# A change to a kernel

A Trainium2 kernel in Tile for eight cores. Each change is traced through the code before it is run; then its result is given, and at the end why.

## The inputs

From the reference program:

~~~python
kernel_name = 'mk_seq_postln_d1_jaxref_r4_790da4'
~~~

The reference program's inputs, by name, type and shape, before any split over the cores:

~~~text
L0_attn_x: bfloat16 [2, 2048, 256]
L0_attn_norm_w: bfloat16 [256]
L0_attn_norm_b: bfloat16 [256]
L0_attn_in_proj_w: bfloat16 [1024, 256]
L0_attn_conv_w: bfloat16 [512, 1, 4]
L0_attn_conv_b: bfloat16 [512]
L0_attn_x_proj_w: bfloat16 [33, 512]
L0_attn_dt_w: bfloat16 [512, 1]
L0_attn_dt_b: bfloat16 [512]
L0_attn_A_log: bfloat16 [512, 16]
L0_attn_D_skip: bfloat16 [512]
L0_attn_out_proj_w: bfloat16 [256, 512]
L0_ffn_router_w: bfloat16 [256, 8]
L0_ffn_router_b: bfloat16 [8]
L0_ffn_w1: bfloat16 [8, 256, 1024]
L0_ffn_b1: bfloat16 [8, 1024]
L0_ffn_w2: bfloat16 [8, 1024, 256]
L0_ffn_b2: bfloat16 [8, 256]
~~~

## The kernel

This version passes the check below.

~~~python
import numpy as np
import ml_dtypes
from concourse import mybir
import concourse.bass as bass
F = mybir.dt.float32
B = mybir.dt.bfloat16
A = mybir.ActivationFunctionType
O = mybir.AluOpType
ALL = [list(range(8))]
NP = 4
T = 128
CAP = 640
NE = 8
def input_shard_spec():
    return {}
def _consts():
    ident = np.eye(128, dtype=np.float32)
    tri = np.triu(np.ones((128, 128), np.float32))
    red = np.zeros((128, 8, 192), np.float32)
    for i in range(8):
        for dd in range(8):
            red[dd * 16:dd * 16 + 16, i, 64 + 8 * i + dd] = 1
    ind = np.zeros((128, 4, 128), np.float32)
    for q in range(4):
        ind[q, q, :] = 1
    ones = np.ones((128, 128), np.float32)
    one32 = np.zeros((128, 128), np.float32)
    one32[32] = 1
    c = np.concatenate([ident, 2 * ident, tri, ones, red.reshape(128, -1), ind.reshape(128, -1), one32], 1)
    return c.astype(ml_dtypes.bfloat16)
def _percore():
    t = np.zeros((8, 128, 160), np.float32)
    for r in range(8):
        t[r, :, 0] = 1.0 if r > 0 else 0.0
        for q in range(r):
            t[r, q, 32:160] = 1.0
    return t.astype(ml_dtypes.bfloat16)
def kernel(tc, ins, outs):
    nc = tc.nc
    v, s, g, pe = nc.vector, nc.scalar, nc.gpsimd, nc.tensor
    I = {k[3:] if k.startswith("L0_") else k: a[tuple(slice(None) for _ in a.shape)] for k, a in ins.items()}
    pid = nc.sync.partition_id()
    cdram = nc.inline_tensor(_consts(), name="ctab")
    pdram = nc.inline_tensor(_percore(), name="ptab")
    from contextlib import ExitStack
    with ExitStack() as st:
        cp = st.enter_context(tc.sbuf_pool(name="const", bufs=1))
        wk = st.enter_context(tc.sbuf_pool(name="work", bufs=2))
        sc = st.enter_context(tc.sbuf_pool(name="scan", bufs=3))
        pc3 = st.enter_context(tc.sbuf_pool(name="piece", bufs=4))
        tp = st.enter_context(tc.sbuf_pool(name="tmp", bufs=1))
        ps_gen = st.enter_context(tc.psum_pool(name="psg", bufs=6))
        ps_y = st.enter_context(tc.psum_pool(name="psy", bufs=1))
        ps_o = st.enter_context(tc.psum_pool(name="pso", bufs=1))
        with tc.manual_schedule(engines={mybir.EngineType.Activation}):
            _body(tc, nc, I, outs, pid, cdram, pdram, cp, wk, sc, pc3, tp, ps_gen, ps_y, ps_o)
def _body(tc, nc, I, outs, pid, cdram, pdram, cp, wk, sc, pc3, tp, ps_gen, ps_y, ps_o):
    v, s, g, pe = nc.vector, nc.scalar, nc.gpsimd, nc.tensor
    def setE():
        s.preload_act_table_set("natural_log_exp_and_others")
    def setG():
        s.preload_act_table_set("gelu_and_others")
    setE()
    xf = I["attn_x"].flatten_outer_dims()
    xv = xf.rearrange("(p r t) d -> p r t d", p=NP, r=8)
    ct = cp.tile([128, 4 * 128 + 1536 + 512 + 128], B, name="ct")
    ident, ident2, tri, ones = (ct[:, k * 128:(k + 1) * 128] for k in range(4))
    red = ct[:, 512:2048].rearrange("p (i c) -> p i c", i=8)
    ind = ct[:, 2048:2560].rearrange("p (q c) -> p q c", q=4)
    one32 = ct[:, 2560:2688]
    x_sb = cp.tile([128, NP, 256], B, name="x_sb")
    xh_sb = cp.tile([NP * 3, 256], B, name="xh_sb")
    vb = cp.tile([128, 16], B, name="vb")
    cw_b = cp.tile([128, 4, 4], B, name="cw_b")
    cbr = cp.tile([1, 512], B, name="cbr")
    dtr = cp.tile([1, 2, 512], B, name="dtr")
    al_b = cp.tile([128, 4, 2], B, name="al_b")
    pt = cp.tile([128, 160], B, name="pt")
    wi_n = wk.tile([128, 8, 256], B, name="wi_n", tag="oa", bufs=1)
    xw_n = wk.tile([33, 512], B, name="xw_n", tag="dl")
    wo_n = [wk.tile([128, 4, 128], B, name="wo_n", tag="hs", bufs=6) for _ in range(2)]
    wiv = I["attn_in_proj_w"].rearrange("(a p) d -> p a d", p=128)
    nc.scalar.dma_start(ct[:, :128], cdram[:, :128])
    nc.scalar.dma_start(wi_n[:, :4], wiv[:, :4])
    nc.sync.dma_start(x_sb[:, 0, :], xv[0, bass.ds(pid, 1), :, :].rearrange("o t d -> t (o d)"))
    nc.scalar.dma_start(vb[:, 0:2], I["attn_norm_w"].rearrange("(k p) -> p k", p=128))
    nc.scalar.dma_start(vb[:, 2:4], I["attn_norm_b"].rearrange("(k p) -> p k", p=128))
    nc.scalar.dma_start(cw_b[:], I["attn_conv_w"].rearrange("(a p) o k -> p a (o k)", p=128))
    prev = (pid + 7) % 8
    nc.sync.dma_start(xh_sb[0:3, :], xv[0, bass.ds(prev, 1), 125:128, :].rearrange("o t d -> (o t) d"))
    for p in range(1, NP):
        nc.sync.dma_start(xh_sb[3 * p:3 * p + 3, :], xf[bass.ds(pid * 128 + (p * 1024 - 3), 3), :])
    nc.sync.dma_start(x_sb[:, 1:, :], xv[1:, bass.ds(pid, 1), :, :].rearrange("p o t d -> t (p o) d"))
    nc.sync.dma_start(pt[:], pdram[bass.ds(pid, 1), :, :].rearrange("o p c -> p (o c)"))
    nc.scalar.dma_start(ct[:, 128:512], cdram[:, 128:512])
    nc.scalar.dma_start(wi_n[:, 4:], wiv[:, 4:])
    nc.scalar.dma_start(cbr[:], I["attn_conv_b"].rearrange("(o c) -> o c", o=1))
    nc.scalar.dma_start(xw_n[:], I["attn_x_proj_w"])
    g.dma_start(dtr[:, 0, :], I["attn_dt_w"].rearrange("c o -> o c"))
    g.dma_start(dtr[:, 1, :], I["attn_dt_b"].rearrange("(o c) -> o c", o=1))
    g.dma_start(vb[:, 4:8], I["attn_D_skip"].rearrange("(k p) -> p k", p=128))
    al = I["attn_A_log"].rearrange("(a s b d) n -> s (d n) a b", a=4, s=8, b=2)
    for b in range(2):
        nc.sync.dma_start(al_b[:, :, b], al[bass.ds(pid, 1), :, :, b].rearrange("o p a -> p (o a)"))
    nc.sync.dma_start(ct[:, 512:2048], cdram[:, 512:2048])
    g.dma_start(ct[:, 2048:], cdram[:, 2048:])
    for b in range(2):
        g.dma_start(wo_n[b][:], I["attn_out_proj_w"][b * 128:(b + 1) * 128, :].rearrange("p (a c) -> p a c", a=4))
    rw = cp.tile([128, 2, NE], B, name="rw")
    g.dma_start(rw[:], I["ffn_router_w"].rearrange("(k p) e -> p k e", p=128))
    rb = cp.tile([1, NE], B, name="rb")
    g.dma_start(rb[:], I["ffn_router_b"].rearrange("(o e) -> o e", o=1))
    bb = cp.tile([128, 2048], B, name="bb")
    g.memset(bb[:], 0.0)
    b1 = bb[:].rearrange("q (e h m) -> q e h m", e=NE, h=2)
    b2 = bb[:].rearrange("q (e d) -> q e d", e=NE)
    g.dma_start(b1[0:4], I["ffn_b1"].rearrange("e (h q m) -> q e h m", h=2, q=4))
    g.dma_start(b2[32:33], I["ffn_b2"].rearrange("(o e) d -> o e d", o=1))
    w1 = cp.tile([128, NE, 2, 1024], B, name="w1")
    w2 = cp.tile([128, NE, 8, 256], B, name="w2")
    pmask = pt[:, 0:1]
    ltsel = pt[:8, 32:160]
    def load_weights(c):
        e, w = 2 * (c % 4), c // 4
        if w == 0:
            nc.scalar.dma_start(w1[:, e:e + 2].rearrange("p e k h -> p (e k) h"),
                                I["ffn_w1"][e:e + 2].rearrange("e (k p) h -> p (e k) h", p=128))
        else:
            nc.scalar.dma_start(w2[:, e:e + 2].rearrange("p e q d -> p (e q) d"),
                                I["ffn_w2"][e:e + 2].rearrange("e (q p) d -> p (e q) d", p=128))
    eps = cp.tile([128, 1], F, name="eps")
    v.memset(eps[:], 1e-5)
    def tr_ps(shape):
        return ps_gen.tile(shape, B, name="g")
    def layer_stats(dst, src, P):
        st6 = wk.tile([P, 6], F, name="st6")
        v.bn_stats(st6[:], src)
        v.bn_aggr(dst, st6[:])
    mv = cp.tile([128, NP + 1, 2], F, name="mv")
    rs = cp.tile([128, NP + 1], F, name="rs")
    v.memset(mv[:], 1.0)
    layer_stats(mv[:, 0, :], x_sb[:, 0, :], 128)
    layer_stats(mv[:NP * 3, NP, :], xh_sb[:], NP * 3)
    s.activation(rs[:, 0:1], mv[:, 0, 1:2], A.Ln, bias=eps[:])
    s.activation(rs[:, 0:1], rs[:, 0:1], A.Exp, scale=-0.5)
    for p in range(1, NP):
        layer_stats(mv[:, p, :], x_sb[:, p, :], 128)
    s.activation(rs[:, 1:], mv[:, 1:, 1], A.Ln, bias=eps[:])
    s.activation(rs[:, 1:], rs[:, 1:], A.Exp, scale=-0.5)
    vf = cp.tile([128, 4], F, name="vf")
    v.tensor_copy(vf[:], vb[:, 0:4])
    nw, nb = vf[:, 0:2], vf[:, 2:4]
    xnh = cp.tile([NP * 3, 256], B, name="xnh")
    hT = cp.tile([128, 2, NP * 3], B, name="hT")
    def halo():
        v.tensor_scalar(xnh[:], xh_sb[:], mv[:NP * 3, NP, 0:1], rs[:NP * 3, NP:NP + 1], O.subtract, O.mult)
        ph = tr_ps([128, 2, 16])
        for k in range(2):
            pe.transpose(ph[:, k, :NP * 3], xnh[:, k * 128:(k + 1) * 128], ident[:NP * 3, :NP * 3])
        for k in range(2):
            v.tensor_scalar(hT[:, k, :], ph[:, k, :NP * 3], nw[:, k:k + 1], nb[:, k:k + 1], O.mult, O.add)
        for p in (0, 2):
            v.tensor_tensor(hT[:, :, 3 * p:3 * p + 3], hT[:, :, 3 * p:3 * p + 3], pmask[:, :, None].broadcast_to([128, 2, 3]), O.mult)
    PIECE = [dict() for _ in range(NP)]
    def preA(p):
        d = PIECE[p]
        xn = wk.tile([128, 256], B, name="xn")
        v.tensor_scalar(xn[:], x_sb[:, p, :], mv[:, p, 0:1], rs[:, p:p + 1], O.subtract, O.mult)
        pw = tr_ps([128, 2, 128])
        for k in range(2):
            pe.transpose(pw[:, k, :], xn[:, k * 128:(k + 1) * 128], ident)
        xT = wk.tile([128, 2, 131], B, name="xT")
        for k in range(2):
            s.activation(xT[:, k, 3:131], pw[:, k, :], A.Identity, bias=nb[:, k:k + 1], scale=nw[:, k:k + 1])
        yield
        v.tensor_copy(xT[:, :, 0:3], hT[:, :, 3 * p:3 * p + 3])
        xi = wk.tile([128, 4, 131], B, name="xi")
        for a2 in range(2):
            pi = ps_gen.tile([128, 2, 131], F, name="g")
            for b in range(2):
                a = 2 * a2 + b
                for k in range(2):
                    pe.matmul(pi[:, b], wiT[:, k, a * 128:(a + 1) * 128], xT[:, k], start=(b == 0 and k == 0), stop=(b == 1 and k == 1))
            s.activation(xi[:, 2 * a2:2 * a2 + 2], pi[:], A.Copy)
        yield
        pcv = ps_gen.tile([128, 4, 128], F, name="g")
        for a in range(4):
            pe.matmul(pcv[:, a], cbr[:, a * 128:(a + 1) * 128], ones[0:1, :], start=a == 0, stop=False)
            for k in range(4):
                pe.matmul(pcv[:, a], diag[:, 4 * a + k, :], xi[:, a, k:k + 128], start=False, stop=(a == 3 and k == 3))
        th = wk.tile([128, 4, 128], B, name="th")
        s.activation(th[:], pcv[:], A.Tanh)
        xc = wk.tile([128, 4, 128], B, name="xc")
        v.scalar_tensor_tensor(xc[:], th[:], 1.0, pcv[:], O.add, O.mult)
        yield
        pz = ps_gen.tile([128, 4, 128], F, name="g")
        for a in range(4):
            for k in range(2):
                pe.matmul(pz[:, a], wiT[:, k, 512 + a * 128:512 + (a + 1) * 128], xT[:, k, 3:131], start=(a == 0 and k == 0), stop=(a == 3 and k == 1))
        thz = wk.tile([128, 4, 128], B, name="thz", tag="th")
        s.activation(thz[:], pz[:], A.Tanh)
        sz = pc3.tile([128, 4, 128], B, name="sz")
        v.scalar_tensor_tensor(sz[:], thz[:], 1.0, pz[:], O.add, O.mult)
        yield
        px0 = ps_gen.tile([1, 128], F, name="g")
        for a in range(4):
            pe.matmul(px0[:], xwT[:, a, 0:1], xc[:, a], start=a == 0, stop=a == 3)
        xr = wk.tile([1, 128], B, name="xr")
        v.tensor_copy(xr[:], px0[:])
        bc = wk.tile([128, 2, 128], B, name="bc")
        pb = ps_gen.tile([128, 2, 128], F, name="g")
        for w in range(2):
            for a in range(4):
                pe.matmul(pb[:, w], wx[:, a, w, :], xc[:, a], start=(w == 0 and a == 0), stop=(w == 1 and a == 3))
        v.tensor_copy(bc[:], pb[:])
        d.update(xc=xc, xr=xr, bc=bc, sz=sz)
    early = [preA(0), preA(1)]
    setG()
    next(early[0])
    halo()
    next(early[1])
    wiT = cp.tile([128, 2, 1024], B, name="wiT")
    for hh in range(2):
        for k in range(2):
            pw = tr_ps([128, 4, 128])
            for a in range(4):
                pe.transpose(pw[:, a, :], wi_n[:, hh * 4 + a, k * 128:(k + 1) * 128], ident)
            v.tensor_scalar(wiT[:, k, hh * 512:(hh + 1) * 512], pw[:].rearrange("p a c -> p (a c)"), 1.0 if hh == 0 else 0.5, None, O.mult)
    v.tensor_scalar(cw_b[:], cw_b[:], 0.5, None, O.mult)
    diag = cp.tile([128, 16, 128], B, name="diag")
    v.tensor_tensor(diag[:], ident[:, None, :].broadcast_to([128, 16, 128]),
                    cw_b[:].rearrange("p a k -> p (a k)")[:, :, None].broadcast_to([128, 16, 128]), O.mult)
    v.tensor_scalar(cbr[:], cbr[:], 0.5, None, O.mult)
    xwT = cp.tile([128, 4, 33], B, name="xwT")
    px = tr_ps([128, 4, 64])
    for a in range(4):
        pe.transpose(px[:, a, :33], xw_n[:, a * 128:(a + 1) * 128], ident[:33, :33])
    v.tensor_copy(xwT[:], px[:, :, :33])
    wx = cp.tile([128, 4, 2, 128], B, name="wx")
    for q in range(2):
        for a in range(4):
            g.tensor_copy(wx[:, a, q, :].rearrange("p (d n) -> p d n", d=8),
                          xwT[:, a, None, 1 + 16 * q:17 + 16 * q].broadcast_to([128, 8, 16]))
    An = cp.tile([128, 8], F, name="An")
    woT = cp.tile([128, 4, 256], B, name="woT")
    def late_prep():
        s.activation(An[:], al_b[:].rearrange("p a b -> p (a b)"), A.Exp)
        v.tensor_scalar(An[:], An[:], -1.0, None, O.mult)
        for b in range(2):
            pw = tr_ps([128, 4, 128])
            for a in range(4):
                pe.transpose(pw[:, a, :], wo_n[b][:, a, :], ident)
            v.tensor_copy(woT[:, :, b * 128:(b + 1) * 128], pw[:])
    def preB(p):
        d = PIECE[p]
        xc, xr, bc = d["xc"], d["xr"], d["bc"]
        pv = ps_gen.tile([128, 4, 128], F, name="g")
        for a in range(4):
            pe.matmul(pv[:, a], dtr[:, 0, a * 128:(a + 1) * 128], xr[:], start=a == 0, stop=False)
            pe.matmul(pv[:, a], dtr[:, 1, a * 128:(a + 1) * 128], ones[0:1, :], start=False, stop=a == 3)
        ex = wk.tile([128, 4, 128], F, name="ex", bufs=1)
        s.activation(ex[:], pv[:], A.Abs)
        s.activation(ex[:], ex[:], A.Exp, scale=-1.0)
        s.activation(ex[:], ex[:], A.Ln, bias=1.0)
        dl = wk.tile([128, 4, 128], B, name="dl")
        v.scalar_tensor_tensor(dl[:], pv[:], 0.0, ex[:], O.max, O.add)
        dxs = wk.tile([128, 4, 128], B, name="dxs")
        v.tensor_tensor(dxs[:], dl[:], xc[:], O.mult)
        bca = pc3.tile([128, 8, 2, 128], B, name="bca", bufs=3)
        dla = pc3.tile([64, 8, 128], B, name="dla", bufs=2)
        dxa = pc3.tile([64, 8, 128], B, name="dxa", bufs=2)
        with tc.collective(replica_groups=ALL, shared_outs=[bca[:], dla[:], dxa[:]], sems=3) as cc:
            i0 = cc.remote_dma_broadcast_einops(bca[:].rearrange("p r q t -> p r (q t)"), bc[:].rearrange("p q t -> p (q t)"),
                                                remote_sem=cc.sems[0], repeat="R p f -> S p R f")
            pat = dict(rearrange="R (S j) a f -> S (a j) R f", sizes={"S": 8, "j": 16})
            i1 = cc.remote_dma_broadcast_einops(dla[:], dl[:], remote_sem=cc.sems[1], **pat)
            i2 = cc.remote_dma_broadcast_einops(dxa[:], dxs[:], remote_sem=cc.sems[2], **pat)
            cc.wait_inc(cc.sems[0], i0, acquire=[bca[:]])
            cc.wait_inc(cc.sems[1], i1, acquire=[dla[:]])
            cc.wait_inc(cc.sems[2], i2, acquire=[dxa[:]])
        xcD = pc3.tile([128, 4, 128], B, name="xcD")
        g.tensor_tensor(xcD[:], xc[:], vb[:, 4:8, None].broadcast_to([128, 4, 128]), O.mult)
        d.update(bca=bca, dla=dla, dxa=dxa, xcD=xcD)
    def scanE(p):
        d = PIECE[p]
        d["da"], d["b"] = [], []
        for i in range(8):
            dx = sc.tile([128, 8, 128], B, name="dx")
            nc.sync.dma_start(dx[:].rearrange("p r t -> p (r t)"),
                              d["dxa"][8 * i:8 * i + 8].rearrange("p r t -> p (r t)")[:, None].broadcast_to([8, 16, 1024]))
            da = sc.tile([128, 1024], B, name="da", bufs=8)
            nc.sync.dma_start(da[:], d["dla"][8 * i:8 * i + 8].rearrange("p r t -> p (r t)")[:, None].broadcast_to([8, 16, 1024]))
            s.activation(da[:], da[:], A.Exp, scale=An[:, i:i + 1])
            if p < 2 and i % 2 == 0:
                load_weights(4 * p + i // 2)
            b = sc.tile([128, 1024], B, name="b")
            eng = g if i % 8 != 7 else v
            eng.tensor_tensor(b[:].rearrange("p (r t) -> p r t", r=8), dx[:], d["bca"][:, :, 0, :], O.mult)
            d["da"].append(da)
            d["b"].append(b)
    hlast = [None] * 8
    def scanD(p):
        d = PIECE[p]
        py = ps_y.tile([128, 8, 64], F, name="py")
        for i in range(8):
            h_ = sc.tile([128, 1024], B, name="h", bufs=2)
            v.tensor_tensor_scan(h_[:], d["da"][i][:], d["b"][i][:], 0.0 if p % 2 == 0 else hlast[i], O.mult, O.add)
            if p % 2 == 0:
                hlast[i] = cp.tile([128, 1], F, name=f"hl{p}_{i}")[:]
                g.tensor_copy(hlast[i], h_[:, 1023:1024])
            hc = sc.tile([128, 8, 128], B, name="hc", bufs=2)
            v.tensor_tensor(hc[:], h_[:].rearrange("p (r t) -> p r t", r=8), d["bca"][:, :, 1, :], O.mult)
            for h in range(2):
                pe.matmul(py[:], red[:, i, 64 - 64 * h:192 - 64 * h], hc[:, :, 64 * h:64 * h + 64], start=(i == 0 and h == 0), stop=(i == 7 and h == 1))
        d["py"] = py
    cnts = []
    def post1(p):
        d = PIECE[p]
        ysb = wk.tile([128, 8, 64], B, name="ysb", bufs=1)
        s.activation(ysb[:], d["py"][:], A.Copy)
        ya = wk.tile([128, 8, 64], B, name="ya", bufs=1)
        with tc.collective(replica_groups=ALL, shared_outs=[ya[:]], sems=1) as cc:
            (r0,) = cc.sems
            inc = cc.remote_dma_broadcast_einops(
                ya[:], ysb[:], remote_sem=r0, rearrange="R (c j) S t -> S (R j) c t", sizes={"j": 16})
            cc.wait_inc(r0, inc, acquire=[ya[:]])
        gt = wk.tile([128, 4, 128], B, name="gt")
        for h in range(2):
            v.tensor_tensor(gt[:, :, 64 * h:64 * h + 64], ya[:, 4 * h:4 * h + 4, :], d["xcD"][:, :, 64 * h:64 * h + 64], O.add)
        v.tensor_tensor(gt[:], gt[:], d["sz"][:], O.mult)
        pa = ps_gen.tile([128, 256], F, name="g")
        pe.matmul(pa[:], ident2, x_sb[:, p, :], start=True, stop=False)
        for a in range(4):
            pe.matmul(pa[:], gt[:, a, :], woT[:, a, :], start=False, stop=a == 3)
        mvp = wk.tile([128, 2], F, name="mvp")
        layer_stats(mvp[:], pa[:], 128)
        r1 = wk.tile([128, 1], F, name="r1")
        s.activation(r1[:], mvp[:, 1:2], A.Ln, bias=eps[:])
        s.activation(r1[:], r1[:], A.Exp, scale=-0.5)
        x1 = wk.tile([128, 256], B, name="x1")
        v.tensor_scalar(x1[:], pa[:], mvp[:, 0:1], r1[:], O.subtract, O.mult)
        pw = tr_ps([128, 2, 128])
        for k in range(2):
            pe.transpose(pw[:, k, :], x1[:, k * 128:(k + 1) * 128], ident)
        x1T = wk.tile([128, 2, 128], B, name="x1T")
        v.tensor_copy(x1T[:], pw[:])
        pl_ = ps_gen.tile([128, NE], F, name="g")
        pe.matmul(pl_[:], ones[0:1, :], rb[:], start=True, stop=False)
        for k in range(2):
            pe.matmul(pl_[:], x1T[:, k, :], rw[:, k, :], start=False, stop=k == 1)
        lg = wk.tile([128, NE], F, name="lg")
        v.tensor_copy(lg[:], pl_[:])
        m8 = wk.tile([128, 8], F, name="m8")
        v.max(m8[:], lg[:])
        mk = wk.tile([128, NE], B, name="mk")
        v.tensor_scalar(mk[:], lg[:], m8[:, 1:2], None, O.is_ge)
        pcn = ps_gen.tile([1, NE], F, name="g")
        pe.matmul(pcn[:], ones[:, 0:1], mk[:], start=True, stop=True)
        cn = wk.tile([1, NE], B, name="cn")
        v.tensor_copy(cn[:], pcn[:])
        ca = cp.tile([8, NE], B, name=f"ca{p}")
        with tc.collective(replica_groups=ALL, shared_outs=[ca[:]], sems=1) as cc:
            (r0,) = cc.sems
            inc = cc.remote_dma_broadcast_einops(ca[:], cn[:], remote_sem=r0, repeat="R o e -> S (R o) e")
            cc.wait_inc(r0, inc, acquire=[ca[:]])
        cnts.append(ca)
        nm = wk.tile([128, 1], F, name="nm")
        v.tensor_scalar(nm[:], m8[:, 0:1], -1.0, None, O.mult)
        sm = wk.tile([128, 1], F, name="sm")
        ge = wk.tile([128, NE], F, name="ge")
        s.activation(ge[:], lg[:], A.Exp, bias=nm[:], accum_out=sm[:])
        rc = wk.tile([128, 1], F, name="rc")
        v.reciprocal(rc[:], sm[:])
        gm = wk.tile([128, NE], F, name="gm")
        v.scalar_tensor_tensor(gm[:], ge[:], rc[:], mk[:], O.mult, O.mult)
        pp = ps_gen.tile([128, NE], F, name="g")
        pe.matmul(pp[:], tri, mk[:], start=True, stop=False)
        for q in range(p):
            pe.matmul(pp[:], ones[:8, :], cnts[q][:], start=False, stop=False)
        pe.matmul(pp[:], ltsel, ca[:], start=False, stop=True)
        w = wk.tile([128, NE], F, name="w")
        v.scalar_tensor_tensor(w[:], pp[:], CAP + 0.5, gm[:], O.is_lt, O.mult)
        d.update(x1=x1, x1T=x1T, w=w)
    def moeG(p):
        d = PIECE[p]
        d["hs"] = []
        for e in range(NE):
            for h in range(2):
                phh = ps_gen.tile([128, 4, 128], F, name="g")
                pe.matmul(phh[:], b1[:, e, h, :], ind, start=True, stop=False)
                for q in range(4):
                    for k in range(2):
                        c = (h * 4 + q) * 128
                        pe.matmul(phh[:, q, :], w1[:, e, k, c:c + 128], d["x1T"][:, k, :], start=False, stop=(q == 3 and k == 1))
                hs = wk.tile([128, 4, 128], B, name="hs", bufs=6)
                s.activation(hs[:], phh[:], A.Gelu)
                d["hs"].append(hs)
    def moeE(p):
        d = PIECE[p]
        acc = wk.tile([128, 256], F, name="acc")
        for e in range(NE):
            po = ps_o.tile([128, 256], F, name="po")
            pe.matmul(po[:], one32, b2[:, e, :], start=True, stop=False)
            for h in range(2):
                for q in range(4):
                    pe.matmul(po[:], d["hs"][2 * e + h][:, q, :], w2[:, e, h * 4 + q, :], start=False, stop=(h == 1 and q == 3))
            v.scalar_tensor_tensor(acc[:], po[:], d["w"][:, e:e + 1], d["x1"][:] if e == 0 else acc[:], O.mult, O.add)
        mv2 = wk.tile([128, 2], F, name="mv2")
        layer_stats(mv2[:], acc[:], 128)
        r2 = wk.tile([128, 1], F, name="r2")
        s.activation(r2[:], mv2[:, 1:2], A.Ln, bias=eps[:])
        s.activation(r2[:], r2[:], A.Exp, scale=-0.5)
        ot = wk.tile([128, 256], B, name="ot")
        v.tensor_scalar(ot[:], acc[:], mv2[:, 0:1], r2[:], O.subtract, O.mult)
        oa = wk.tile([128, 8, 256], B, name="oa", bufs=1)
        with tc.collective(replica_groups=ALL, shared_outs=[oa[:]], sems=1) as cc:
            (r0,) = cc.sems
            inc = cc.remote_dma_broadcast_einops(oa[:], ot[:], remote_sem=r0, repeat="R p f -> S p R f")
            cc.wait_inc(r0, inc, acquire=[oa[:]])
        of = outs[0][:, :, :].flatten_outer_dims().rearrange("(p r t) d -> p t r d", p=NP, r=8)
        nc.sync.dma_start(of[p], oa[:])
    def lock(*gens):
        gens = list(gens)
        while gens:
            gens = [q for q in gens if next(q, 0) is None]
    lock(*early)
    setE()
    preB(0)
    preB(1)
    late_prep()
    scanE(0)
    setG()
    lock(preA(2), preA(3))
    setE()
    preB(2)
    preB(3)
    scanD(0)
    scanE(1)
    scanD(1)
    post1(0)
    setG()
    moeG(0)
    setE()
    scanE(2)
    moeE(0)
    scanD(2)
    post1(1)
    setG()
    moeG(1)
    setE()
    scanE(3)
    moeE(1)
    scanD(3)
    post1(2)
    setG()
    moeG(2)
    setE()
    moeE(2)
    post1(3)
    setG()
    moeG(3)
    setE()
    moeE(3)
~~~

## The check

Each version is built for the chip and then run in the instruction-level simulator with its race detector on. The run must end, and the outputs must be finite and agree with the reference within bounds. A version can fail by a data race, a semaphore race, a deadlock, NaN or inf, wrong values, a read of memory that it has not written, or a refusal by the build. The simulator fills memory that was never written with NaN and refuses most reads of bytes that still belong to an earlier tile. Tile gives a tile its slot at its first write; tiles of one tag take their slots in the order in which the code first writes them, while other ready work may be reordered; a deadlock over slots is found when the kernel is built. The race detector takes semaphore waits and drains, with what follows from them, as order. Queue order serves between TensorE's matmuls and transposes, except in the row-tile case below; on another engine it does not order a compute instruction's write after an earlier compute instruction's read, whatever the distance. It also counts as data races, when nothing orders them, two engines on one PSUM bank and 32-partition quadrant, reads included; two matmuls from different row tiles of one tiling mode into one bank and quadrant; and two Pool instructions in which different Q7 cores both read or both write the same 16 partitions, the cores being counted from each operand's start partition. A wait on an engine's compute instruction covers its earlier compute instructions. Most reads of SBUF or PSUM bytes last written under another tensor's name are refused, padding included.

## Change 1, to the kernel above

~~~diff
--- before.py
+++ after.py
@@ -128,6 +128,8 @@
         else:
             nc.scalar.dma_start(w2[:, e:e + 2].rearrange("p e q d -> p (e q) d"),
                                 I["ffn_w2"][e:e + 2].rearrange("e (q p) d -> p (e q) d", p=128))
+    for c in range(3):
+        load_weights(c)
     eps = cp.tile([128, 1], F, name="eps")
     v.memset(eps[:], 1e-5)
     def tr_ps(shape):
@@ -291,8 +293,8 @@
             da = sc.tile([128, 1024], B, name="da", bufs=8)
             nc.sync.dma_start(da[:], d["dla"][8 * i:8 * i + 8].rearrange("p r t -> p (r t)")[:, None].broadcast_to([8, 16, 1024]))
             s.activation(da[:], da[:], A.Exp, scale=An[:, i:i + 1])
-            if p < 2 and i % 2 == 0:
-                load_weights(4 * p + i // 2)
+            if (p == 0 and i == 0) or (p == 1 and i % 2 == 0):
+                load_weights(3 + i // 2 + p)
             b = sc.tile([128, 1024], B, name="b")
             eng = g if i % 8 != 7 else v
             eng.tensor_tensor(b[:].rearrange("p (r t) -> p r t", r=8), dx[:], d["bca"][:, :, 0, :], O.mult)
@@ -317,7 +319,7 @@
     def post1(p):
         d = PIECE[p]
         ysb = wk.tile([128, 8, 64], B, name="ysb", bufs=1)
-        s.activation(ysb[:], d["py"][:], A.Copy)
+        v.tensor_copy(ysb[:], d["py"][:])
         ya = wk.tile([128, 8, 64], B, name="ya", bufs=1)
         with tc.collective(replica_groups=ALL, shared_outs=[ya[:]], sems=1) as cc:
             (r0,) = cc.sems
@@ -364,6 +366,10 @@
             inc = cc.remote_dma_broadcast_einops(ca[:], cn[:], remote_sem=r0, repeat="R o e -> S (R o) e")
             cc.wait_inc(r0, inc, acquire=[ca[:]])
         cnts.append(ca)
+        d.update(x1=x1, x1T=x1T, m8=m8, lg=lg, mk=mk, ca=ca)
+    def post2(p):
+        d = PIECE[p]
+        m8, lg, mk, ca = d["m8"], d["lg"], d["mk"], d["ca"]
         nm = wk.tile([128, 1], F, name="nm")
         v.tensor_scalar(nm[:], m8[:, 0:1], -1.0, None, O.mult)
         sm = wk.tile([128, 1], F, name="sm")
@@ -380,7 +386,7 @@
         pe.matmul(pp[:], ltsel, ca[:], start=False, stop=True)
         w = wk.tile([128, NE], F, name="w")
         v.scalar_tensor_tensor(w[:], pp[:], CAP + 0.5, gm[:], O.is_lt, O.mult)
-        d.update(x1=x1, x1T=x1T, w=w)
+        d.update(w=w)
     def moeG(p):
         d = PIECE[p]
         d["hs"] = []
@@ -429,35 +435,21 @@
     preB(1)
     late_prep()
     scanE(0)
+    scanD(0)
     setG()
     lock(preA(2), preA(3))
     setE()
     preB(2)
     preB(3)
-    scanD(0)
     scanE(1)
-    scanD(1)
-    post1(0)
-    setG()
-    moeG(0)
-    setE()
-    scanE(2)
-    moeE(0)
-    scanD(2)
-    post1(1)
-    setG()
-    moeG(1)
-    setE()
-    scanE(3)
-    moeE(1)
-    scanD(3)
-    post1(2)
-    setG()
-    moeG(2)
-    setE()
-    moeE(2)
-    post1(3)
-    setG()
-    moeG(3)
-    setE()
-    moeE(3)
+    for p in range(NP):
+        post1(p)
+        if p + 1 < NP:
+            scanD(p + 1)
+        setG()
+        moeG(p)
+        setE()
+        if p + 2 < NP:
+            scanE(p + 2)
+        post2(p)
+        moeE(p)
~~~

### Trace

1. The diff by hunk.
 - Hunk 1 calls `load_weights(c)` for c = 0, 1, 2 during setup and writes `w1[:, 0:6]` from the scalar DMA queue.
 - Hunk 2 changes when `scanE` loads weights and which index it passes.
 - Hunk 3 moves the `ysb` copy out of bank `py` from ScalarE to VectorE.
 - Hunks 4 and 5 split `post1`: everything after `cnts.append(ca)` becomes `post2`, which makes `nm, sm, ge, rc, gm, pp, w`. `m8, lg, mk, ca` pass through the dictionary.
 - Hunk 6 moves `scanD(0)` ahead of `preA(2)`, and rewrites the tail as a loop: `post1(p)`, `scanD(p+1)`, `moeG(p)`, `scanE(p+2)`, `post2(p)`, `moeE(p)`.

2. Weight loads. Does every chunk still get written once? Setup gives c = 0, 1, 2. `(p == 0 and i == 0)` gives 3 + 0 + 0 = 3. For p = 1, i = 0, 2, 4, 6 gives 3 + i//2 + 1 = 4, 5, 6, 7. With `e, w = 2 * (c % 4), c // 4`, chunks 0 to 3 fill w1 for experts 0 to 7 and chunks 4 to 7 fill w2. `w1` and `w2` are created above the setup call. All eight pairs are written before `moeG(0)` and `moeE(0)` in the code, so the reads have a producer.

3. The `ysb` copy. `v.tensor_copy(ysb[:], d["py"][:])` reads fp32 PSUM and writes bf16 SBUF. The PSUM page of the Trainium skill gives VectorE PSUM reads; its write-dtype rule concerns PSUM destinations, and here the destination is SBUF. `py` has one slot: `scanD(1)` writes py(1) after the copy of py(0) has released it, and that copy needs only the finished matmuls of `scanD(0)`. That is legal and free of a cycle.

4. Does moving `scanD(0)` strand a scan slot? `da` has 8 slots: `scanE(0)` fills 8, `scanD(0)` reads 8, `scanE(1)` refills, `scanD(1)` reads within trip p = 0, then `scanE(2)` refills. `b` has 3: b 3 of piece 1 needs scan 0 of `scanD(1)`, which needs `da` 0 and an `h` slot, then py(1), free once `ysb` is copied. `dla` has 2: dla(3) in `preB(3)` needs dla(1) released by the DMAs of `scanE(1)`, and those DMAs need neither dla(3) nor its collective. `dxa(1)` is released through `dx` and `b`, hence through `scanD(1)`, which reaches back only to the py(0) copy. Nothing on these lines depends on itself.

5. New names in `post2`. `m8, lg, mk` have two slots each and `ca` its own tile; `post2(p)` reads them before `post1(p+1)` is coded, so at most one generation is pending. `cnts[q]` for q < p was appended by earlier trips. Trip p = 0 has an empty loop; p = 3 reads cnts[0..2]. Each operand is written under its own name first.

6. Next question: can `moeG(p)` finish before `post2(p)` has produced `w`? Take p = 0. `hs = wk.tile([128, 4, 128], B, name="hs", bufs=6)` is made 16 times, numbered 0 to 15. The two `wo_n` tiles of that tag are released by the transposes in `late_prep`, so six slots are available. Gelus 0 to 5 write hs 0 to 5, experts 0, 1, 2. Gelu 6 needs hs 0 released, and only `moeE(0)` reads hs.

7. `moeE(0)`, e = 0: `po = ps_o.tile(...)` has one slot (`bufs=1`). Its matmuls read hs 0 and 1 and release them, so gelus 6 and 7 can write. Gelu 8 needs hs 2, read by the e = 1 matmuls. Those write the next `po`, which needs the slot of the first `po`, whose last reader is `v.scalar_tensor_tensor(acc[:], po[:], d["w"][:, e:e + 1], ...)` for e = 0. That line needs `w`.

8. Who makes `w`? In `post2(0)`, `v.scalar_tensor_tensor(w[:], pp[:], CAP + 0.5, gm[:], ...)` needs `gm`, and `gm` needs `s.activation(ge[:], lg[:], A.Exp, ...)`. The code puts that activation after all 16 gelus, after `setE()` and after the exps of `scanE(2)`. With `tc.manual_schedule(engines={mybir.EngineType.Activation})` the ScalarE stream follows code order, as the table preloads also require, so `ge` stands behind gelu 8. The chain is gelu 8 → hs 2 → po(e = 1) → acc(e = 0) → w → ge → gelu 8. It closes on itself.

9. Does that rest on the ScalarE order alone? A second path tests it. `pp = ps_gen.tile([128, NE], F, name="g")` shares the tag `g`, 6 slots, with the 16 `phh` tiles of `moeG(0)`, and first writes in one tag go in code order, so pp follows phh 15. phh 15 needs phh 9 released by gelu 9; gelu 9 needs hs 3 released; hs 3 is read by the e = 1 matmuls, which wait on `w`, which reads `pp`. This also closes without using the ScalarE order, so reordering of other ready work cannot escape it.

10. In the earlier version, `ge`, `pp` and `w` all stood inside `post1(0)`, ahead of `moeG(0)`. There acc(e = 0) had its `w` while the gelus were still running, and six hs slots could circulate. The move of these lines behind `moeG` is what ties the two together; `bufs=6` and `ps_o` with `bufs=1` are unchanged.

11. Weighing. The weight loads, the VectorE copy, the scan slots and the carried names all close. The slot cycle is met in trip p = 0, on every schedule, by two independent chains, and a cycle over slots is found when the kernel is built, before any race or value could show. The forecast is a deadlock between gelu 8 or 9 of `moeG(0)` and the `w` of `post2(0)`.

Verdict before the run: it deadlocks (chance of passing: 3 in 100).

### Result

The version deadlocked.

~~~text
concourse.bass_interp.DeadlockException: Deadlock detected!
Tile po_1265 (needed by I-1266, InstMatmult from kernel.py::409) is waiting for a slot of tag 'po' (without tag= or offset=, a tile's tag is its name) of pool 'pso' (bufs=1); all of that tag's slots are held by po_1254.
Tile b_1209 (needed by I-1210, InstTensorTensor from kernel.py::300) is waiting for a slot of tag 'b' (without tag= or offset=, a tile's tag is its name) of pool 'scan' (bufs=3); all of that tag's slots are held by b_1188, b_1195, b_1202.
Tile dx_1225 (needed by I-1226, InstDMACopy from kernel.py::291) is waiting for a slot of tag 'dx' (without tag= or offset=, a tile's tag is its name) of pool 'scan' (bufs=3); all of that tag's slots are held by dx_1204, dx_1211, dx_1218.
Tile da_1668 (needed by I-1669, InstDMACopy from kernel.py::294) is waiting for a slot of tag 'da' (without tag= or offset=, a tile's tag is its name) of pool 'scan' (bufs=8); all of that tag's slots are held by da_1185, da_1192, da_1199, da_1206, da_1213, da_1220, da_1227, da_1234.
Tile hs_1096 (needed by I-1097, InstActivation from kernel.py::402) is waiting for a slot of tag 'hs' (without tag= or offset=, a tile's tag is its name) of pool 'work' (bufs=6); all of that tag's slots are held by hs_1024, hs_1036, hs_1048, hs_1060, hs_1072, hs_1084.
Tile g_1158 (needed by I-1159, InstMatmult from kernel.py::396) is waiting for a slot of tag 'g' (without tag= or offset=, a tile's tag is its name) of pool 'psg' (bufs=6); all of that tag's slots are held by g_1086, g_1098, g_1110, g_1122, g_1134, g_1146.
If the tiles on a line above must be live at the same time, raise bufs= for their tag or give some of them another tag.
Core 0, ins I-1109, InstActivation from kernel.py::402 deadlocked waiting for instruction I-1097, InstActivation from kernel.py::402 to start in instruction I-1109
[cut]
~~~

## Trying a fix

Steps 7 and 8 found it. `hs_1096` is gelu 8, `po_1265` is the e = 1 tile, and `po_1254` is held for want of `w`. The repair lets all 16 gelus run ahead of `post2`, so tag `hs` gets 16 slots, in its `wo_n` use too.

~~~diff
--- before.py
+++ after.py
@@ -79,5 +79,5 @@
     wi_n = wk.tile([128, 8, 256], B, name="wi_n", tag="oa", bufs=1)
     xw_n = wk.tile([33, 512], B, name="xw_n", tag="dl")
-    wo_n = [wk.tile([128, 4, 128], B, name="wo_n", tag="hs", bufs=6) for _ in range(2)]
+    wo_n = [wk.tile([128, 4, 128], B, name="wo_n", tag="hs", bufs=16) for _ in range(2)]
     wiv = I["attn_in_proj_w"].rearrange("(a p) d -> p a d", p=128)
     nc.scalar.dma_start(ct[:, :128], cdram[:, :128])
@@ -399,5 +399,5 @@
                         c = (h * 4 + q) * 128
                         pe.matmul(phh[:, q, :], w1[:, e, k, c:c + 128], d["x1T"][:, k, :], start=False, stop=(q == 3 and k == 1))
-                hs = wk.tile([128, 4, 128], B, name="hs", bufs=6)
+                hs = wk.tile([128, 4, 128], B, name="hs", bufs=16)
                 s.activation(hs[:], phh[:], A.Gelu)
                 d["hs"].append(hs)
~~~

All 16 gelus of a trip find slots, the `g` slots drain, and `ge`, `pp` and `w` follow. The next trip's gelus wait only for the previous `moeE`. Ten more slots of 1024 bytes raise the count from about 197,000 to about 207,300 bytes per partition, under the limit of about 208 KiB. The `b`, `dx` and `da` waits lead back to the same gelus. A space reserve left out of that count, or a hidden race, is the remaining risk. Chance of passing: 84 in 100.

The patched version passed the check.

The run confirms that 16 slots of `hs` fit and close no new cycle; the patched version was not run on a chip. The patch cures the fault and keeps the change whole. It gives up SBUF space. By recount 14 slots would do, since hs 0 and 1 come free before `w`. Putting `post2(p)` ahead of `moeG(p)` would also mend it. "wait only for the previous `moeE`" is true of `hs` slots alone; gelus also wait for their matmuls.

## Why change 1 failed

A slot comes free only when its tile's last use, read or write, has finished, so a producer must not stand behind writes that wait for slots which its own consumer frees, directly or, as here, through another slot (`po`). The order of `ge` behind the gelus comes from `tc.manual_schedule` in the code, and that of `pp` behind the `phh` tiles from the check's rule on first writes of one tag. Before the change, both lines stood in `post1(0)`, ahead of `moeG(0)`, which protected them.

On a chip. The build stops while the instructions are being ordered, so no program exists and nothing reaches a chip.

The trace in hindsight. Steps 6 to 8 decided it, and the message and the patched version bear them out: with more `hs` slots and the code order unchanged, the deadlock is gone. Step 9's path passes through the same `hs` slots, so the patch opens it too. Step 11 calls the two chains independent, which is too strong: they share the links from `hs` over `po` and `acc` to `w`. The runs do not tell the two paths apart. The patched version keeps the weight loads, the VectorE copy, the new `scanD` order and the carried names, so steps 2 to 5 hold in that run.

To carry over. When a value's producer is moved behind a loop that fills a small ring of slots, check whether the consumer that frees those slots needs that value, itself or through a slot that it must wait for. Do it both for the engine held to code order and for the tags that the producer shares with the loop.
